# A change to a kernel

A Trainium2 kernel in raw Bass. Each change is traced through the code before it is run; then its result is given, and at the end why.

## The inputs

From the reference program:

~~~python
kernel_name = 'mk_metaformer_d1_conv_nhwc128_r2_3d5edc'
_drawn_inputs = setup_inputs
def setup_inputs(seed: int=0):
    np.random.seed(seed)
    _w = jnp.asarray
    def _rec_inputs():
        import jax
        import jax.numpy as jnp
        _gk = jax.random.key(seed)
        x = -0.0003972 + 0.9999 * jax.random.normal(jax.random.fold_in(_gk, 1), (1, 160, 160, 64), jnp.float32)
        return x
    x = _rec_inputs()
    def _L0_conv_setup():
        import jax, jax.numpy as jnp
        import numpy as np
        B, N, D, H, DH = (1, 160, 64, 4, 32)
        INNER = H * DH
        key = jax.random.key(seed)
        ks = jax.random.split(key, 7)
        sd = D ** (-0.5)
        return {'pairwise_repr': jax.random.normal(ks[0], (B, N, N, D), dtype=jnp.float32), 'mask': jnp.ones((B, N), dtype=bool), 'Wq': jax.random.normal(ks[1], (D, INNER), dtype=jnp.float32) * sd, 'Wk': jax.random.normal(ks[2], (D, INNER), dtype=jnp.float32) * sd, 'Wv': jax.random.normal(ks[3], (D, INNER), dtype=jnp.float32) * sd, 'Wg': jax.random.normal(ks[4], (D, INNER), dtype=jnp.float32) * sd, 'Wo': jax.random.normal(ks[5], (INNER, D), dtype=jnp.float32) * INNER ** (-0.5), 'Wb': jax.random.normal(ks[6], (D, H), dtype=jnp.float32) * sd}
    _L0_conv_all = _L0_conv_setup()
    _L0_conv_in = {k: v for k, v in _L0_conv_all.items() if k in ('mask', 'Wq', 'Wk', 'Wv', 'Wg', 'Wo', 'Wb')}
    del _L0_conv_all
    def _L0_ffn_setup():
        import jax, jax.numpy as jnp
        import numpy as np
        B, N, D, C, E, K = (8, 4096, 64, 64, 8, 2)
        key = jax.random.key(seed)
        k0, k1, k2 = jax.random.split(key, 3)
        x = jax.random.normal(k0, (B, N, D), dtype=jnp.float32)
        router_w = jax.random.normal(k1, (D, E), dtype=jnp.float32) * 0.05
        router_b = jnp.zeros((E,), dtype=jnp.float32)
        expert_w = jax.random.normal(k2, (E, D, C), dtype=jnp.float32) * (1.0 / np.sqrt(D))
        expert_b = jnp.zeros((E, C), dtype=jnp.float32)
        return {'x': x, 'router_w': router_w, 'router_b': router_b, 'expert_w': expert_w, 'expert_b': expert_b}
    _L0_ffn_all = _L0_ffn_setup()
    _L0_ffn_in = {k: v for k, v in _L0_ffn_all.items() if k in ('router_w', 'router_b', 'expert_w', 'expert_b')}
    del _L0_ffn_all
    return {'x': x, 'L0_conv_mask': _L0_conv_in['mask'], 'L0_conv_Wq': _L0_conv_in['Wq'], 'L0_conv_Wk': _L0_conv_in['Wk'], 'L0_conv_Wv': _L0_conv_in['Wv'], 'L0_conv_Wg': _L0_conv_in['Wg'], 'L0_conv_Wo': _L0_conv_in['Wo'], 'L0_conv_Wb': _L0_conv_in['Wb'], 'L0_ffn_router_w': _L0_ffn_in['router_w'], 'L0_ffn_router_b': _L0_ffn_in['router_b'], 'L0_ffn_expert_w': _L0_ffn_in['expert_w'], 'L0_ffn_expert_b': _L0_ffn_in['expert_b']}
def setup_inputs(seed=0):
    import zlib
    import numpy as np
    out = dict(_drawn_inputs(seed))
    spreads = {'L0_ffn_router_b': (0.0, 0.1), 'L0_ffn_expert_b': (0.0, 0.1)}
    factors = {}
    for name, (base, spread) in spreads.items():
        noise = np.random.default_rng([zlib.crc32(name.encode()), seed]).standard_normal(out[name].shape)
        drawn = base * np.exp(spread * noise) if base else spread * noise
        out[name] = jnp.asarray(drawn.astype(out[name].dtype))
    for name, factor in factors.items():
        out[name] = (out[name] * factor).astype(out[name].dtype)
    return out
~~~

## The kernel

This version passes the check below. Parts that the changes do not touch are left out, as marked.

~~~python
from contextlib import ExitStack
import concourse.bass as bass
from concourse import mybir
ALU = mybir.AluOpType
ACT = mybir.ActivationFunctionType
AX = mybir.AxisListType
F32 = mybir.dt.float32
F16 = mybir.dt.float16
P = 128
N = 160
D = 64
H = 4
DH = 32
E = 8
RG = 4
# ... lines 16 to 21 stand in the diff
UP = 16.0
SCALE = DH ** -0.5
EPS1, EPS2 = 1e-6, 1e-5
FAR = 1e30
ROOT_D = float(D) ** 0.5
def need(eng, sem, value):
    if isinstance(value, int) and value <= 0:
        return
    eng.wait_ge(sem, value)
def build(nc, x, WqT, WkT, Wv, Wg, Wo, Wb, router_w, router_b, expert_w, expert_b, mask, out):
    with ExitStack() as ctx:
        def sb(name, shape, dt=F32):
            return ctx.enter_context(nc.sbuf_tensor(name, shape, dt))
        def sem(name):
            return ctx.enter_context(nc.semaphore(name))
        ps_scores = [[ctx.enter_context(nc.psum_tensor(f"ps_scores{a}{b}", [P, 512], F32))
                      for b in range(2)] for a in range(2)]
        ps_y = ctx.enter_context(nc.psum_tensor("ps_y", [P, 512], F32))
        ps_pt = ctx.enter_context(nc.psum_tensor("ps_pt", [P, 512], F32))
# ... lines 41 to 58 stand in the diff
        eb_raw = sb("eb_raw", [P, T, D])
        eb_hi = sb("eb_hi", [P, T, D], F16)
        eb_diff = sb("eb_diff", [P, T, D])
        eb_sel = sb("eb_sel", [P, T, D], F16)
        is_lo = sb("is_lo", [P, 2])
        bias32 = sb("bias32", [P, NT, N])
# ... lines 65 to 83 stand in the diff
        v_main = [sb(f"v_main{a}", [P, RG, P]) for a in range(2)]
        v_bd = [sb(f"v_bd{a}", [P, RG, H, DH]) for a in range(2)]
        gate = [sb(f"gate{a}", [P, TG]) for a in range(2)]
# ... lines 87 to 98 left out
        x1 = [sb(f"x1_{a}", [P, T, D]) for a in range(2)]
# ... lines 100 to 108 left out
        add2 = [sb(f"add2{a}", [P, 2, D]) for a in range(2)]
        ymix = sb("ymix", [P, T, D])
# ... lines 111 to 125 stand in the diff
        rinv_done, pnm_done, pnr_done, tr_done = sem("rinv_done"), sem("pnm_done"), sem("pnr_done"), sem("tr_done")
        alpha_done, beta_done, ptm_done, ptb_done = sem("alpha_done"), sem("beta_done"), sem("ptm_done"), sem("ptb_done")
        v_done, v_evac, vr_done, vr_evac = sem("v_done"), sem("v_evac"), sem("vr_done"), sem("vr_evac")
        g_done, g_evac = sem("g_done"), sem("g_evac")
        av_done, og_done, ogh_done, ogl_done = sem("av_done"), sem("og_done"), sem("ogh_done"), sem("ogl_done")
        wo_done, x1_done = sem("wo_done"), sem("x1_done")
        ln2A, ln2P, ln2S, hi2_ready, lo2_ready = sem("ln2A"), sem("ln2P"), sem("ln2S"), sem("hi2_ready"), sem("lo2_ready")
        t2_done, xs2_done = sem("t2_done"), sem("xs2_done")
        rt_done, lg_done, rt_step, rt_exp = sem("rt_done"), sem("lg_done"), sem("rt_step"), sem("rt_exp")
# ... lines 135 to 137 left out
        res_stored = [sem(f"res_stored{a}") for a in range(2)]
        x_flat = x.rearrange("a r j d -> (a r j d)")
        out_flat = out.rearrange("a r j d -> (a r j d)")
        b_flat = b_dram.rearrange("r h j -> (r h j)")
        tokens = lambda flat, start: flat[bass.ds(start, TG * D)].rearrange("(p t d) -> p t d", p=P, t=T)
        KE = ctx.enter_context(nc.Block())
        def pairs_loop(eng, body, first, end):
            with eng.Fori(0, (end - first) // 2) as i:
                body(i * 2 + first, first % 2)
# ... lines 147 to 157 stand in the diff
            step(2, 0, (1, 1, 1, 0, 1))
            pairs_loop(eng, lambda n, a: step(n, a, (1, 1, 1, 1, 1)), 3, GROUPS - 1)
            step(GROUPS - 1, 1, (1, 1, 1, 1, 0))
            step(GROUPS, 0, (0, 1, 1, 1, 0))
            step(GROUPS + 1, 1, (0, 0, 1, 1, 0))
# ... lines 163 to 171 stand in the diff
                ld(w_raw[rows, V0:V0 + 128], Wv)
# ... lines 173 to 235 stand in the diff
                load_res(g, a)
                store(g - 4, a)
# ... lines 238 to 246 left out
        def _(pool):
# ... lines 248 to 252 left out
            pool.memset(eps2[:], D * EPS2).then_inc(const_ready, 1)
            pool.memset(c_stack[:], 0.0).then_inc(const_ready, 1)
            pool.memset(is_lo[:], 0.0).then_inc(const_ready, 1)
            for e in range(E):
                pool.memset(order[:, :, e], float(E - e)).then_inc(const_ready, 1)
            pool.wait_ge(const_ready, 16)
            pool.affine_select(out=ident[:], in_=ident[:], compare_op=ALU.not_equal, fill=1.0, base=0,
                               pattern=[[-1, P]], channel_multiplier=1).then_inc(const_ready, 1)
            pool.affine_select(out=is_lo[:, 0:1], in_=is_lo[:, 0:1], compare_op=ALU.is_gt, fill=1.0, base=80,
# ... lines 262 to 278 stand in the diff
                pool.wait_ge(rinv_done, 4 * g + r + 1)
                need(pool, beta_done, 4 * g + r - 1)
                pool.tensor_tensor(pn_main[a][:], probs[a][:, 0:H, 0:P],
                                   rinv[a][:, 0:H].unsqueeze(2).broadcast_to([P, H, P]), ALU.mult).then_inc(pnm_done, 1)
            def og_low(g, r):
                pool.wait_ge(ogh_done, 4 * g + r + 1)
                pool.tensor_tensor(og_lo[:, N * r:N * r + N], og[:, N * r:N * r + N], og_hi[:, N * r:N * r + N],
                                   ALU.subtract).then_inc(ogl_done, 1)
            def mix(g, t):
# ... lines 288 to 291 left out
                pool.tensor_tensor(add2[a][:], add1[a][:, 0:2, :], add1[a][:, 2:4, :], ALU.add).then_inc(mix_step, 1)
# ... lines 293 to 295 left out
                pool.tensor_tensor(ymix[:, t, :], add2[a][:, 0, :], add2[a][:, 1, :], ALU.add).then_inc(mix_step, 1)
            def step(n, a, do):
                att, wo, ex, fin, _ = do
                for r in range(RG):
# ... lines 300 to 306 stand in the diff
                    if r == 2 and fin: mix(n - 3, 3)
                    if r == 2 and fin: mix(n - 3, 4)
# ... lines 309 to 332 stand in the diff
                act.wait_ge(max_done, 8 * n + 2 * r + u + 1)
                need(act, pnm_done, 4 * n + r - 1)
                need(act, pnr_done, 2 * (4 * n + r - 1))
# ... lines 336 to 364 left out
            def tanh_gate(n, a, c):
                act.wait_ge(g_done, 2 * n + c + 1)
                need(act, og_done, 4 * (n - 1))
                act.activation(gate[a][:, CH * c:CH * c + CH], ps_m[:, 0:CH], ACT.Tanh,
                               scale=0.5 / UP).then_inc(g_evac, 1)
# ... lines 370 to 373 left out
            def router_exp(g):
                act.wait_ge(rt_step, 21 * g + 12)
                act.activation(rs[:, 5, :], rs[:, 4, :], ACT.Exp, scale=1.0 / UP).then_inc(rt_exp, 1)
            def keep_coef(g):
                act.wait_ge(ct_done, g + 1)
                act.activation(c_t[:], ps_m16[:, 0:P], ACT.Copy).then_inc(ct_evac, 1)
            def step(n, a, do):
                att, wo, ex, fin, more = do
                for r in range(RG):
                    g1, r1, on1 = back(n, r, 1, do)
                    g2, r2, on2 = back(n, r, 2, do)
# ... lines 385 to 391 stand in the diff
                    if r == 2 and more: y_high(n + 1, 0, 1)
                    if att: exp(n, r, 0)
                    if r == 2 and ex: keep_xs2(n - 2)
                    if on2: pt_alpha(g2, r2)
                    if r == 0 and att: y_high(n, 1, 1)
# ... lines 397 to 403 stand in the diff
                    if on3: og_high(g3, r3)
                    if r == 0 and att: tanh_gate(n, a, 1)
                    if r == 3 and ex: router_exp(n - 2)
# ... lines 407 to 410 left out
        def _(dve):
            made = [0]
            def prep(ins):
# ... lines 414 to 479 stand in the diff
                dve.wait_ge(s_done, i + 1)
                dve.tensor_reduce(negmax[a][:, k0:k1],
                                  ps_scores[a][u][:, 0:(k1 - k0) * N].rearrange("i (k j) -> i k j", j=N),
                                  AX.X, ALU.max, negate=True).then_inc(max_done, 1)
# ... lines 484 to 504 left out
            def gated(n, r, a):
# ... lines 506 to 509 left out
                dve.scalar_tensor_tensor(out=og[:, N * r:N * r + N], in0=gate[a][:, N * r:N * r + N], scalar=1.0,
                                         in1=ps_o[:, 0:N], op0=ALU.add, op1=ALU.mult).then_inc(og_done, 1)
            def keep_v_rest(n, a):
                dve.wait_ge(vr_done, n + 1)
                need(dve, av_done, 4 * (n - 1))
                dve.tensor_tensor(v_bd[a][:],
                                  ps_m[:, 0:RG * DH].rearrange("j (r e) -> j r e", r=RG).unsqueeze(2).broadcast_to([P, RG, H, DH]),
                                  headmask[:].unsqueeze(1).unsqueeze(3).broadcast_to([P, RG, H, DH]),
# ... lines 518 to 529 stand in the diff
                flat = coef[:].rearrange("p t e -> p (t e)")
                for k in steps:
                    if k == 0:
                        dve.wait_ge(rt_done, g + 1)
                        tt(L, ps_m[:, 0:T * E].rearrange("p (t e) -> p t e", t=T), rb[:], ALU.add).then_inc(lg_done, 1)
# ... lines 535 to 573 left out
            def finish(g, a):
# ... lines 575 to 579 left out
                dve.scalar_tensor_tensor(out=res[a][:], in0=yall[:], scalar=1.0 / UP, in1=x1[a][:],
                                         op0=ALU.mult, op1=ALU.add).then_inc(res_done, 1)
            def step(n, a, do):
                att, wo, ex, fin, more = do
                b = 1 - a
                for r in range(RG):
                    g1, r1, on1 = back(n, r, 1, do)
                    g2, r2, on2 = back(n, r, 2, do)
                    g3, r3, on3 = back(n, r, 3, do)
                    if att: row_max(n, r, 0)
# ... lines 590 to 596 stand in the diff
                    if r == 2 and more: y_low(n + 1, 0, 1)
                    if r == 3 and ex: route(n - 2, range(4, 7))
                    if att: row_max(n, r, 1)
                    if r == 0 and att: keep_v_rest(n, a)
                    if r == 1 and fin: weigh(n - 3, 2)
                    if r == 3 and ex: route(n - 2, range(7, 9))
                    if r == 3 and wo: attention_out(n - 1, b)
                    if r == 3 and ex: route(n - 2, range(9, 13))
# ... lines 605 to 611 stand in the diff
                    if r == 1 and more: y_low(n + 1, 0, 0)
                    if r == 2 and more: y_low(n + 1, 0, 3)
                    if r == 1 and fin: weigh(n - 3, 4)
                    if r == 2 and ex: route(n - 2, range(0, 1))
                    if r == 3 and ex: route(n - 2, range(13, 22))
                    if r == 3 and ex: weigh(n - 2, 0)
            for h in range(H):
                y_low(0, 0, h)
            run_steps(dve, step)
# ... lines 621 to 652 stand in the diff
                    pe.wait_ge(xs_loaded[a], 16 * g + 32 - 16 * a)
                need(pe, ylo_done, i)
                cols = xs[a][:, CH * c:CH * c + CH]
                mm(ps_y[:, 0:CH], lhsT=g_hi[:, h, :], rhs=cols, start=True, stop=False)
                mm(ps_y[:, 0:CH], lhsT=g_lo[:, h, :], rhs=cols, start=False, stop=True).then_inc(y_done, 1)
            def scores(n, r, u, a):
# ... lines 659 to 661 left out
                full, part = xs[a][:, N * r:N * r + N], xs_mask[a][:, N * r:N * r + N]
# ... lines 663 to 711 left out
            def project_v(n, a):
                take_m(v_evac, n + 1)
                for r in range(RG):
                    cols = xs[a][:, N * r:N * r + P]
                    mm(ps_m[:, P * r:P * r + P], lhsT=cols, rhs=w_hi[:, V0:V0 + P], start=True, stop=False)
                    last = mm(ps_m[:, P * r:P * r + P], lhsT=cols, rhs=w_lo[:, V0:V0 + P], start=False, stop=True)
                last.then_inc(v_done, 1)
            def project_v_rest(n, a):
                take_m(vr_evac, n + 1)
                for r in range(RG):
                    cols = xs[a][:, N * r + P:N * r + N]
                    for h in range(H):
                        o = ps_m[32 * h:32 * h + 32, DH * r:DH * r + DH]
                        mm(o, lhsT=cols, rhs=w_hi[:, V0 + DH * h:V0 + DH * h + DH], start=True, stop=False)
                        last = mm(o, lhsT=cols, rhs=w_lo[:, V0 + DH * h:V0 + DH * h + DH], start=False, stop=True)
                last.then_inc(vr_done, 1)
            def project_gate(n, a, c):
                take_m(g_evac, 2 * n + c + 1)
                cols = xs[a][:, CH * c:CH * c + CH]
                mm(ps_m[:, 0:CH], lhsT=w_hi[:, G0:G0 + P], rhs=cols, start=True, stop=False)
# ... lines 732 to 738 stand in the diff
                for t in range(T):
                    mm(ps_m[:, E * t:E * t + E], lhsT=xs2[:, t, :], rhs=w_hi[:, R0:R0 + E], start=True, stop=False)
                    last = mm(ps_m[:, E * t:E * t + E], lhsT=xs2[:, t, :], rhs=w_lo[:, R0:R0 + E], start=False, stop=True)
                last.then_inc(rt_done, 1)
            def project_out(g):
                take_m(x1_done, g + 1)
                pe.wait_ge(ogl_done, 4 * g + 4)
                for t in range(T):
# ... lines 747 to 749 left out
                    last = mm(o, lhsT=og_lo[:, t:TG:T], rhs=w_hi[:, O0:O0 + D], start=False, stop=True)
# ... lines 751 to 765 left out
            def step(n, a, do):
                att, wo, ex, fin, more = do
                b = 1 - a
                if not isinstance(n, int) or n >= 3: reader[:] = prod_done, 5 * (n - 3) + 1
                elif n == 2: reader[:] = x1_done, n - 1
                elif n == 1: reader[:] = g_evac, 2 * n
                for r in range(RG):
                    g2, r2, on2 = back(n, r, 2, do)
                    g3, r3, on3 = back(n, r, 3, do)
                    if att: scores(n, r, 0, a)
                    if r == 0 and att: project_v(n, a)
                    if r == 1 and fin: experts(n - 3, 1)
                    if r == 2 and fin: turn_coef(n - 3)
                    if r == 0 and att: y_of(n, 1, 0, a)
                    if r == 1 and att: y_of(n, 1, 3, a)
                    if r == 2 and more: y_of(n + 1, 0, 1, b)
                    if att: scores(n, r, 1, a)
                    if r == 0 and att: project_v_rest(n, a)
                    if r == 1 and fin: experts(n - 3, 2)
                    if r == 2 and ex: turn2(n - 2, a)
                    if r == 3 and wo: project_out(n - 1)
                    if on2: alpha(g2, r2)
                    if r == 0 and att: y_of(n, 1, 1, a)
                    if r == 2 and more: y_of(n + 1, 0, 2, b)
                    if on2: beta(g2, r2)
                    if r == 0 and att: project_gate(n, a, 0)
                    if r == 1 and fin: experts(n - 3, 3)
                    if r == 2 and fin: expert_bias(n - 3)
                    if on3: attend(g3, r3, a if r == 3 else b, on2)
                    if r == 0 and att: y_of(n, 1, 2, a)
                    if r == 1 and more: y_of(n + 1, 0, 0, b)
                    if r == 2 and more: y_of(n + 1, 0, 3, b)
                    if r == 0 and att: project_gate(n, a, 1)
                    if r == 1 and fin: experts(n - 3, 4)
                    if r == 2 and ex: router(n - 2)
                    if r == 3 and ex: experts(n - 2, 0)
# ... lines 802 to 825 left out
~~~

## The check

Each version is built for the chip and then run in the instruction-level simulator with its race detector on. The run must end, and the outputs must be finite and agree with the reference within bounds. A version can fail by a data race, a semaphore race, a deadlock, NaN or inf, wrong values, a read of memory that it has not written, or a refusal by the build. The simulator fills memory that was never written with NaN and refuses most reads of bytes that still belong to an earlier tile.

## Change 1, to the kernel above

~~~diff
--- before.py
+++ after.py
@@ -16,6 +16,8 @@
 TG = RG * N
 T = TG // P
 GROUPS = N // RG
+PAIRS = GROUPS // 2
+T2 = 2 * T
 REST = N - P
 CH = TG // 2
 NT = H + 1
@@ -41,18 +43,18 @@
         ps_o = ctx.enter_context(nc.psum_tensor("ps_o", [P, 512], F32))
         ps_m = ctx.enter_context(nc.psum_tensor("ps_m", [P, 512], F32))
         ps_m16 = ps_m[:].bitcast(F16)
+        turned16 = [[ps_m16, ps_pt[:].bitcast(F16)], [ps_scores[0][k][:].bitcast(F16) for k in range(2)]]
+        ps_bias = [ps_y, ps_o]
         ident = sb("ident", [P, P])
         ident16 = sb("ident16", [P, P], F16)
         headmask = sb("headmask", [P, H])
-        half = sb("half", [P, T])
-        eps1, eps2 = sb("eps1", [P, T]), sb("eps2", [P, T])
+        half = sb("half", [P, T2])
+        eps1, eps2 = sb("eps1", [P, T2]), sb("eps2", [P, T2])
         order = sb("order", [P, T, E])
         w_raw = sb("w_raw", [P, 844])
-        w_up = sb("w_up", [P, 844])
         w_hi = sb("w_hi", [P, 844], F16)
         w_lo = sb("w_lo", [P, 844], F16)
         qk_raw = sb("qk_raw", [P, 2, P])
-        g_up = sb("g_up", [P, H, P])
         g_hi = sb("g_hi", [P, H, P], F16)
         g_lo = sb("g_lo", [P, H, P], F16)
         rb = sb("rb", [P, T, E])
@@ -65,19 +67,20 @@
         bias_hi = sb("bias_hi", [P, NT, N], F16)
         bias_lo = sb("bias_lo", [P, NT, N], F16)
         V0, G0, X0, R0, B0, O0 = 0, 128, 256, 768, 776, 780
-        xin = [sb(f"xin{a}", [P, T, D]) for a in range(2)]
-        ln_s = [sb(f"ln_s{a}", [P, 4, T]) for a in range(2)]
-        xc = [sb(f"xc{a}", [P, T, D]) for a in range(2)]
-        sq = [sb(f"sq{a}", [P, T, D]) for a in range(2)]
-        xn = [sb(f"xn{a}", [P, T, D]) for a in range(2)]
-        hl = [sb(f"hl{a}", [P, T, 2, D], F16) for a in range(2)]
-        ln_v = [sb(f"ln_v{a}", [P, T]) for a in range(2)]
+        xin = [sb(f"xin{a}", [P, T2, D]) for a in range(2)]
+        ln_s = [sb(f"ln_s{a}", [P, 4, T2]) for a in range(2)]
+        xc = [sb(f"xc{a}", [P, T2, D]) for a in range(2)]
+        sq = [sb(f"sq{a}", [P, T2, D]) for a in range(2)]
+        xn = [sb(f"xn{a}", [P, T2, D]) for a in range(2)]
+        hl = [sb(f"hl{a}", [P, T2, 2, D], F16) for a in range(2)]
+        ln_v = [sb(f"ln_v{a}", [P, T2]) for a in range(2)]
+        xs_pair = [sb(f"xs_pair{a}", [P, 2 * TG], F16) for a in range(2)]
         xs_all = sb("xs_all", [P, GROUPS * TG], F16)
         wb = sb("wb", [P, 2, 32], F16)
         mask_u8 = sb("mask_u8", [P, N], mybir.dt.uint8)
         pen = sb("pen", [P, N])
         xs_mask = [sb(f"xs_mask{a}", [P, TG], F16) for a in range(2)]
-        b_stage = [sb(f"b_stage{a}", [P, N]) for a in range(2)]
+        b_stage = [sb(f"b_stage{a}", [P, 2, N]) for a in range(2)]
         xs = [sb(f"xs{a}", [P, TG], F16) for a in range(2)]
         y_hi = [sb(f"y_hi{c}", [P, H, CH], F16) for c in range(2)]
         y_lo = [sb(f"y_lo{c}", [P, H, CH], F16) for c in range(2)]
@@ -111,15 +114,15 @@
         yall = sb("yall", [P, T, D])
         res = [sb(f"res{a}", [P, T, D]) for a in range(2)]
         b_dram = nc.dram_tensor("bias_scratch", [N, 32, N], F32, kind="Internal").ap()
-        w_loaded, const_ready = sem("w_loaded"), sem("const_ready")
-        wprep, gprod_done, w_ready = sem("wprep"), sem("gprod_done"), sem("w_ready")
+        wb_loaded, w_loaded, const_ready = sem("wb_loaded"), sem("w_loaded"), sem("const_ready")
+        wprep, wb_ready, gprod_done, w_ready = sem("wprep"), sem("wb_ready"), sem("gprod_done"), sem("w_ready")
         x_loaded = [sem(f"x_loaded{a}") for a in range(2)]
         sq_done, sq2_done = sem("sq_done"), sem("sq2_done")
         lnA, lnP, lnS, hi_ready, lo_ready = sem("lnA"), sem("lnP"), sem("lnS"), sem("hi_ready"), sem("lo_ready")
         t1_done, xs_made, b_done, b_evac = sem("t1_done"), sem("xs_made"), sem("b_done"), sem("b_evac")
         xs_kept = [sem(f"xs_kept{a}") for a in range(2)]
         b_written = [sem(f"b_written{a}") for a in range(2)]
-        b_loaded, b_ready = sem("b_loaded"), sem("b_ready")
+        b_loaded, b_ready = [sem(f"b_loaded{k}") for k in range(2)], sem("b_ready")
         xs_loaded = [sem(f"xs_loaded{a}") for a in range(2)]
         y_done, yhi_done, ylo_done = sem("y_done"), sem("yhi_done"), sem("ylo_done")
         s_done, max_done, exp_done = sem("s_done"), sem("max_done"), sem("exp_done")
@@ -147,11 +150,11 @@
                 body(i * 2 + (first + 1), 1 - first % 2)
         N_CONST = 16 + 1 + 2
         def run_phase1(eng, step):
-            step(0, 0, 1, 0, 0)
-            step(1, 1, 1, 1, 0)
-            pairs_loop(eng, lambda n, a: step(n, a, 1, 1, 1), 2, GROUPS)
-            step(GROUPS, 0, 0, 1, 1)
-            step(GROUPS + 1, 1, 0, 0, 1)
+            for n in range(5):
+                step(n, n % 2, (1, n >= 1, n >= 2, n >= 3))
+            pairs_loop(eng, lambda n, a: step(n, a, (1, 1, 1, 1)), 5, PAIRS - 1)
+            for n in range(PAIRS - 1, PAIRS + 3):
+                step(n, n % 2, (n < PAIRS, n - 1 < PAIRS, n - 2 < PAIRS, n - 3 < PAIRS))
         def run_steps(eng, step):
             step(0, 0, (1, 0, 0, 0, 1))
             step(1, 1, (1, 1, 0, 0, 1))
@@ -163,9 +166,27 @@
             step(GROUPS + 2, 0, (0, 0, 0, 1, 0))
         def back(n, r, k, do):
             return (n, r - k, do[0]) if r >= k else (n - 1, r - k + RG, do[1])
-        N_WLOAD = 2 * 5 + 3 + T + 3 * T + 1
+        N_WLOAD = 2 * 4 + 3 + T + 3 * T + 1
         @KE.sync
         def _(sp):
+            def at(g, size):
+                return g * size if isinstance(g, int) else sp.snap(g * size)
+            def load_x(m, a):
+                start = at(m, 2 * TG * D)
+                need(sp, lnA, 3 * m - 3)
+                sp.dma_start(xin[a][:], x_flat[bass.ds(start, 2 * TG * D)].rearrange("(p t d) -> p t d", p=P, t=T2)).then_inc(x_loaded[a], 16)
+            def keep_xs(m, a):
+                start = at(m, 2 * TG)
+                sp.wait_ge(xs_made, m + 1)
+                sp.dma_start(xs_all[:, bass.ds(start, 2 * TG)], xs_pair[a][:]).then_inc(xs_kept[a], 16)
+            def store_bias(m, a):
+                start = at(m, 2 * P * N)
+                sp.wait_ge(b_evac, m + 1)
+                sp.dma_start(b_flat[bass.ds(start, 2 * P * N)].rearrange("(k p j) -> p k j", k=2, p=P), b_stage[a][:]).then_inc(b_written[a], 16)
+            for m in range(2):
+                load_x(m, m)
+            for half_ in range(2):
+                sp.dma_start(w_raw[64 * half_:64 * half_ + 64, B0:B0 + 4], Wb).then_inc(wb_loaded, 16)
             ld = lambda dst, src: sp.dma_start(dst, src).then_inc(w_loaded, 16)
             for half_ in range(2):
                 rows = slice(64 * half_, 64 * half_ + 64)
@@ -173,63 +194,57 @@
                 ld(w_raw[rows, G0:G0 + 128], Wg)
                 ld(w_raw[rows, X0:X0 + 512].rearrange("p (e c) -> p e c", e=E), expert_w.rearrange("e d c -> d e c"))
                 ld(w_raw[rows, R0:R0 + 8], router_w)
-                ld(w_raw[rows, B0:B0 + 4], Wb)
+            load_x(2, 0)
             ld(w_raw[:, O0:O0 + 64], Wo)
             ld(qk_raw[:, 0, :], WqT)
             ld(qk_raw[:, 1, :], WkT)
+            keep_xs(0, 0)
+            load_x(3, 1)
             for t in range(T):
                 ld(rb[:, t, :], router_b.rearrange("(a e) -> a e", a=1).broadcast_to([P, E]))
             ld(mask_u8[D:P, :], mask.broadcast_to([P - D, N]))
+            keep_xs(1, 1)
+            store_bias(0, 0)
+            load_x(4, 0)
             sp.wait_ge(const_ready, 1)
             for t in range(T):
                 for part in range(3):
                     ld(eb_raw[40 * part + 8 * t:40 * part + 8 * t + 8, t, :], expert_b)
-            def at(g, size):
-                return g * size if isinstance(g, int) else sp.snap(g * size)
-            def load_x(g, a):
-                start = at(g, TG * D)
-                need(sp, lnA, 3 * g - 3)
-                sp.dma_start(xin[a][:], tokens(x_flat, start)).then_inc(x_loaded[a], 16)
-            def keep_xs(g, a):
-                start = at(g, TG)
-                sp.wait_ge(xs_made, g + 1)
-                sp.dma_start(xs_all[:, bass.ds(start, TG)], xs[a][:]).then_inc(xs_kept[a], 16)
-            def store_bias(g, a):
-                start = at(g, P * N)
-                sp.wait_ge(b_evac, g + 1)
-                sp.dma_start(b_flat[bass.ds(start, P * N)].rearrange("(r j) -> r j", j=N), b_stage[a][:]).then_inc(b_written[a], 16)
-            for g in range(2):
-                load_x(g, g)
-            def phase1(g, a):
-                load_x(g + 2, a)
-                keep_xs(g, a)
-                store_bias(g, a)
-            pairs_loop(sp, phase1, 0, GROUPS - 2)
-            for a in range(2):
-                keep_xs(GROUPS - 2 + a, a)
-                store_bias(GROUPS - 2 + a, a)
-            for a in range(2):
-                sp.wait_ge(b_written[a], 16 * (GROUPS // 2))
-            sp.dma_start(bias32[:, 0:H, :], b_dram[0:P, 0:H, :]).then_inc(b_loaded, 16)
-            for h in range(H):
-                sp.dma_start(bias32[32 * h:32 * h + 32, H, :], b_dram[P:N, h, :]).then_inc(b_loaded, 16)
+            def phase1(n, a):
+                keep_xs(n - 2, a)
+                store_bias(n - 3, 1 - a)
+                load_x(n + 1, 1 - a)
+            pairs_loop(sp, lambda n, a: phase1(n, a), 4, PAIRS - 2)
+            phase1(PAIRS - 2, 0)
+            for n in range(PAIRS - 1, PAIRS + 3):
+                if n - 2 < PAIRS: keep_xs(n - 2, n % 2)
+                store_bias(n - 3, 1 - n % 2)
+                if n == PAIRS:
+                    for a in range(2):
+                        sp.wait_ge(b_written[a], 16 * (P // (2 * RG) // 2))
+                    sp.dma_start(bias32[:, 0:H, :], b_dram[0:P, 0:H, :]).then_inc(b_loaded[0], 16)
             def load_xs(g, a):
                 start = at(g, TG)
                 need(sp, s_done, 8 * (g - 1))
                 sp.dma_start(xs[a][:], xs_all[:, bass.ds(start, TG)]).then_inc(xs_loaded[a], 16)
                 sp.dma_start(xs_mask[a][0:D, :], xs_all[0:D, bass.ds(start, TG)]).then_inc(xs_loaded[a], 16)
+            load_xs(0, 0)
+            load_xs(1, 1)
+            for a in range(2):
+                sp.wait_ge(b_written[a], 16 * (PAIRS // 2))
+            for h in range(H):
+                sp.dma_start(bias32[32 * h:32 * h + 32, H, :], b_dram[P:N, h, :]).then_inc(b_loaded[1], 16)
             def load_res(g, a):
                 start = at(g, TG * D)
                 need(sp, x1_done, g - 1)
-                sp.dma_start(xin[a][:], tokens(x_flat, start)).then_inc(x_loaded[a], 16)
+                sp.dma_start(xin[a][:, 0:T], tokens(x_flat, start)).then_inc(x_loaded[a], 16)
             def store(g, a):
                 start = at(g, TG * D)
                 sp.wait_ge(res_done, g + 1)
                 sp.dma_start(tokens(out_flat, start), res[a][:]).then_inc(res_stored[a], 16)
             for a in range(2):
-                sp.wait_ge(xs_kept[a], 16 * (GROUPS // 2))
+                sp.wait_ge(xs_kept[a], 16 * (PAIRS // 2))
             for g in range(2):
-                load_xs(g, g)
                 load_res(g, g)
             def phase2(g, a):
                 load_xs(g, a)
@@ -262,17 +277,17 @@
                                pattern=[[0, 1]], channel_multiplier=-1).then_inc(const_ready, 1)
             pool.affine_select(out=is_lo[:, 1:2], in_=is_lo[:, 1:2], compare_op=ALU.is_ge, fill=1.0, base=-80,
                                pattern=[[0, 1]], channel_multiplier=1).then_inc(const_ready, 1)
-            def ln_scale(g, a, sums, step, eps, own):
+            def ln_scale(g, a, w, sums, step, eps, own):
                 pool.wait_ge(sums, g + 1)
-                pool.tensor_tensor(ln_v[a][:], ln_s[a][:, 2, :], eps[:], ALU.add).then_inc(own, 1)
+                pool.tensor_tensor(ln_v[a][:, 0:w], ln_s[a][:, 2, 0:w], eps[:, 0:w], ALU.add).then_inc(own, 1)
                 pool.wait_ge(own, 3 * g + 1)
-                pool.tensor_tensor(ln_s[a][:, 3, :], ln_v[a][:], half[:], ALU.pow).then_inc(own, 1)
+                pool.tensor_tensor(ln_s[a][:, 3, 0:w], ln_v[a][:, 0:w], half[:, 0:w], ALU.pow).then_inc(own, 1)
                 pool.wait_ge(own, 3 * g + 2)
                 need(pool, step, g - 1)
-                pool.tensor_tensor(xn[a][:], xc[a][:], ln_s[a][:, 3, :].unsqueeze(2).broadcast_to([P, T, D]),
+                pool.tensor_tensor(xn[a][:, 0:w], xc[a][:, 0:w], ln_s[a][:, 3, 0:w].unsqueeze(2).broadcast_to([P, w, D]),
                                    ALU.mult).then_inc(own, 1)
-            def phase1(n, a, g0, g1, g2):
-                if g1: ln_scale(n - 1, 1 - a, lnS, lo_ready, eps1, lnP)
+            def phase1(n, a, do):
+                if do[1]: ln_scale(n - 1, 1 - a, T2, lnS, lo_ready, eps1, lnP)
             run_phase1(pool, phase1)
             def norm_main(g, r):
                 a = r % 2
@@ -300,7 +315,7 @@
                     if wo: og_low(n - 1, r)
                     g1, r1, on = back(n, r, 1, do)
                     if on: norm_main(g1, r1)
-                    if r == 0 and ex: ln_scale(n - 2, a, ln2S, lo2_ready, eps2, ln2P)
+                    if r == 0 and ex: ln_scale(n - 2, a, T, ln2S, lo2_ready, eps2, ln2P)
                     if r == 0 and fin: mix(n - 3, 0)
                     if r == 1 and fin: mix(n - 3, 1)
                     if r == 1 and fin: mix(n - 3, 2)
@@ -309,24 +324,26 @@
             run_steps(pool, step)
         @KE.scalar
         def _(act):
-            def square(g, a, src_done, sums, own):
+            def square(g, a, w, src_done, sums, own):
                 act.wait_ge(src_done, 3 * g + 3)
                 need(act, sums, g - 1)
-                act.activation(sq[a][:], xc[a][:], ACT.Square).then_inc(own, 1)
-            def high(g, a, scaled, transposed, before, own):
+                act.activation(sq[a][:, 0:w], xc[a][:, 0:w], ACT.Square).then_inc(own, 1)
+            def high(g, a, w, scaled, transposed, own):
                 act.wait_ge(scaled, 3 * g + 3)
-                need(act, transposed, before)
-                act.activation(hl[a][:, :, 0, :], xn[a][:], ACT.Copy, scale=ROOT_D).then_inc(own, 1)
-            def make_xs(g, a):
-                act.wait_ge(t1_done, g + 1)
-                need(act, b_done, g)
-                need(act, xs_kept[a], 8 * g - 8 * a)
-                act.activation(xs[a][:].rearrange("c (p t) -> c t p", t=T),
-                               ps_m16[:, 0:TG].rearrange("c (t p) -> c t p", t=T), ACT.Copy).then_inc(xs_made, 1)
-            def phase1(n, a, g0, g1, g2):
-                if g0: square(n, a, lnA, lnS, sq_done)
-                if g2: make_xs(n - 2, a)
-                if g1: high(n - 1, 1 - a, lnP, t1_done, n - 2, hi_ready)
+                need(act, transposed, g - 1)
+                act.activation(hl[a][:, 0:w, 0, :], xn[a][:, 0:w], ACT.Copy, scale=ROOT_D).then_inc(own, 1)
+            def make_xs(m, a):
+                act.wait_ge(t1_done, m + 1)
+                need(act, b_done, m - 1)
+                need(act, xs_kept[a], 8 * m - 8 * a)
+                for k in range(2):
+                    i = act.activation(xs_pair[a][:].rearrange("c (p t) -> c t p", t=T2)[:, T * k:T * k + T],
+                                       turned16[a][k][:, 0:TG].rearrange("c (t p) -> c t p", t=T), ACT.Copy)
+                i.then_inc(xs_made, 1)
+            def phase1(n, a, do):
+                if do[2]: make_xs(n - 2, a)
+                if do[0]: square(n, a, T2, lnA, lnS, sq_done)
+                if do[1]: high(n - 1, 1 - a, T2, lnP, t1_done, hi_ready)
             run_phase1(act, phase1)
             def exp(n, r, u):
                 a, k0, k1 = r % 2, (0, 3)[u], (3, NT)[u]
@@ -385,7 +402,7 @@
                     g3, r3, on3 = back(n, r, 3, do)
                     if on1: exp(g1, r1, 1)
                     if r == 0 and att: keep_v(n, a)
-                    if r == 0 and ex: square(n - 2, a, ln2A, ln2S, sq2_done)
+                    if r == 0 and ex: square(n - 2, a, T, ln2A, ln2S, sq2_done)
                     if r == 2 and fin: keep_coef(n - 3)
                     if r == 0 and att: y_high(n, 1, 0)
                     if r == 1 and att: y_high(n, 1, 3)
@@ -397,7 +414,7 @@
                     if r == 2 and more: y_high(n + 1, 0, 2)
                     if on2: pt_beta(g2, r2)
                     if r == 0 and att: tanh_gate(n, a, 0)
-                    if r == 1 and ex: high(n - 2, a, ln2P, t2_done, n - 2, hi2_ready)
+                    if r == 1 and ex: high(n - 2, a, T, ln2P, t2_done, hi2_ready)
                     if r == 0 and att: y_high(n, 1, 2)
                     if r == 1 and more: y_high(n + 1, 0, 0)
                     if r == 2 and more: y_high(n + 1, 0, 3)
@@ -414,66 +431,78 @@
                 ins.then_inc(wprep, 1)
                 made[0] += 1
                 dve.wait_ge(wprep, made[0])
+            for c in range(2):
+                prep(dve.memset(y_lo[c][D:P, :, :], 32768.0))
+            prep(dve.memset(wb[:], 0.0))
             dve.wait_ge(const_ready, N_CONST)
-            dve.wait_ge(w_loaded, 16 * N_WLOAD)
-            prep(dve.tensor_copy(ident16[:], ident[:]))
             for h in range(H):
                 prep(dve.memset(headmask[32 * h:32 * h + 32, h:h + 1], 1.0 / UP))
-            prep(dve.tensor_scalar(w_up[:], w_raw[:], UP, None, ALU.mult))
-            prep(dve.tensor_copy(w_hi[:], w_up[:]))
-            prep(dve.tensor_tensor(w_lo[:], w_up[:], w_hi[:], ALU.subtract))
-            prep(dve.memset(wb[:], 0.0))
-            prep(dve.tensor_copy(wb[:, 0, 0:H], w_hi[:, B0:B0 + H]))
-            prep(dve.tensor_copy(wb[:, 1, 0:H], w_lo[:, B0:B0 + H]))
-            dve.wait_ge(gprod_done, 1)
-            for h in range(H):
-                prep(dve.tensor_scalar(g_up[:, h, :], ps_scores[h // 2][h % 2][:, 0:P], SCALE * UP, None, ALU.mult))
-            prep(dve.tensor_copy(g_hi[:], g_up[:]))
-            prep(dve.tensor_tensor(g_lo[:], g_up[:], g_hi[:], ALU.subtract))
+            prep(dve.tensor_copy(ident16[:], ident[:]))
+            dve.wait_ge(wb_loaded, 32)
+            prep(dve.tensor_scalar(wb[:, 0, 0:H], w_raw[:, B0:B0 + H], UP, None, ALU.mult))
+            prep(dve.scalar_tensor_tensor(out=wb[:, 1, 0:H], in0=w_raw[:, B0:B0 + H], scalar=UP, in1=wb[:, 0, 0:H],
+                                          op0=ALU.mult, op1=ALU.subtract))
+            dve.nop().then_inc(wb_ready, 1)
+            def total(g, a, w, src, own):
+                dve.tensor_reduce(ln_s[a][:, 0, 0:w], src[a][:, 0:w], AX.X, ALU.add).then_inc(own, 1)
+            def mean(g, a, w, own):
+                dve.wait_ge(own, 3 * g + 1)
+                dve.tensor_scalar(ln_s[a][:, 1, 0:w], ln_s[a][:, 0, 0:w], -1.0 / D, None, ALU.mult).then_inc(own, 1)
+            def center(g, a, w, src, own, used_by_square, used_by_scale):
+                dve.wait_ge(own, 3 * g + 2)
+                need(dve, used_by_square, g - 1)
+                need(dve, used_by_scale, 3 * (g - 1))
+                dve.tensor_tensor(xc[a][:, 0:w], src[a][:, 0:w], ln_s[a][:, 1, 0:w].unsqueeze(2).broadcast_to([P, w, D]),
+                                  ALU.add).then_inc(own, 1)
+            def sum_squares(g, a, w, squared, scaled, own):
+                dve.wait_ge(squared, g + 1)
+                need(dve, scaled, 3 * (g - 1))
+                dve.tensor_reduce(ln_s[a][:, 2, 0:w], sq[a][:, 0:w], AX.X, ALU.add).then_inc(own, 1)
+            def low(g, a, w, high_done, own):
+                dve.wait_ge(high_done, g + 1)
+                dve.scalar_tensor_tensor(out=hl[a][:, 0:w, 1, :], in0=xn[a][:, 0:w], scalar=ROOT_D, in1=hl[a][:, 0:w, 0, :],
+                                         op0=ALU.mult, op1=ALU.subtract).then_inc(own, 1)
+            def phase1(n, a, do):
+                if do[0]:
+                    dve.wait_ge(x_loaded[a], 8 * n + 16 - 8 * a)
+                    total(n, a, T2, xin, lnA)
+                if do[1]: sum_squares(n - 1, 1 - a, T2, sq_done, lnP, lnS)
+                if do[0]: mean(n, a, T2, lnA)
+                if do[2]: low(n - 2, a, T2, hi_ready, lo_ready)
+                if do[0]: center(n, a, T2, xin, lnA, sq_done, lnP)
+                if do[3]:
+                    dve.wait_ge(b_done, n - 2)
+                    need(dve, b_written[1 - a], 8 * (n - 3) - 8 * (1 - a))
+                    dve.tensor_scalar(b_stage[1 - a][:], ps_bias[1 - a][:, 0:2 * N].rearrange("p (k j) -> p k j", k=2),
+                                      1.0 / UP, None, ALU.mult).then_inc(b_evac, 1)
+            run_phase1(dve, phase1)
+            dve.wait_ge(w_loaded, 16 * N_WLOAD)
+            prep(dve.tensor_scalar(w_hi[:, 0:B0], w_raw[:, 0:B0], UP, None, ALU.mult))
+            prep(dve.tensor_scalar(w_hi[:, O0:O0 + D], w_raw[:, O0:O0 + D], UP, None, ALU.mult))
+            prep(dve.scalar_tensor_tensor(out=w_lo[:, 0:B0], in0=w_raw[:, 0:B0], scalar=UP, in1=w_hi[:, 0:B0],
+                                          op0=ALU.mult, op1=ALU.subtract))
+            prep(dve.scalar_tensor_tensor(out=w_lo[:, O0:O0 + D], in0=w_raw[:, O0:O0 + D], scalar=UP, in1=w_hi[:, O0:O0 + D],
+                                          op0=ALU.mult, op1=ALU.subtract))
+            dve.wait_ge(gprod_done, H)
+            g_of = ps_scores[1][0][:].rearrange("p (h c) -> p h c", h=H)
+            prep(dve.tensor_scalar(g_hi[:], g_of, SCALE * UP, None, ALU.mult))
+            prep(dve.scalar_tensor_tensor(out=g_lo[:], in0=g_of, scalar=SCALE * UP, in1=g_hi[:], op0=ALU.mult, op1=ALU.subtract))
+            prep(dve.tensor_scalar(pen[D:P, :], mask_u8[D:P, :], -1.0, 65504.0, ALU.add, ALU.mult))
+            for a in range(2):
+                prep(dve.tensor_copy(xs_mask[a][D:P, :].rearrange("p (r j) -> p r j", r=RG),
+                                     pen[D:P, :].unsqueeze(1).broadcast_to([P - D, RG, N])))
+            dve.nop().then_inc(w_ready, 1)
             prep(dve.tensor_scalar(rb[:], rb[:], UP, None, ALU.mult))
-            prep(dve.tensor_scalar(eb_raw[:], eb_raw[:], UP, None, ALU.mult))
-            prep(dve.tensor_copy(eb_hi[:], eb_raw[:]))
-            prep(dve.tensor_tensor(eb_diff[:], eb_raw[:], eb_hi[:], ALU.subtract))
+            prep(dve.tensor_scalar(eb_hi[:], eb_raw[:], UP, None, ALU.mult))
+            prep(dve.scalar_tensor_tensor(out=eb_diff[:], in0=eb_raw[:], scalar=UP, in1=eb_hi[:], op0=ALU.mult, op1=ALU.subtract))
             prep(dve.tensor_scalar(eb_diff[:], eb_diff[:], is_lo[:, 0:1], None, ALU.mult))
             prep(dve.scalar_tensor_tensor(out=eb_sel[:], in0=eb_hi[:], scalar=is_lo[:, 1:2], in1=eb_diff[:],
                                           op0=ALU.mult, op1=ALU.add))
-            prep(dve.tensor_scalar(pen[D:P, :], mask_u8[D:P, :], -1.0, 65504.0, ALU.add, ALU.mult))
-            for a in range(2):
-                for r in range(RG):
-                    prep(dve.tensor_copy(xs_mask[a][D:P, N * r:N * r + N], pen[D:P, :]))
-                prep(dve.memset(y_lo[a][D:P, :, :], 32768.0))
-            dve.nop().then_inc(w_ready, 1)
-            def center(g, a, src, own, used_by_square, used_by_scale):
-                dve.tensor_reduce(ln_s[a][:, 0, :], src[a][:], AX.X, ALU.add).then_inc(own, 1)
-                dve.wait_ge(own, 3 * g + 1)
-                dve.tensor_scalar(ln_s[a][:, 1, :], ln_s[a][:, 0, :], -1.0 / D, None, ALU.mult).then_inc(own, 1)
-                dve.wait_ge(own, 3 * g + 2)
-                need(dve, used_by_square, g - 1)
-                need(dve, used_by_scale, 3 * (g - 1))
-                dve.tensor_tensor(xc[a][:], src[a][:], ln_s[a][:, 1, :].unsqueeze(2).broadcast_to([P, T, D]),
-                                  ALU.add).then_inc(own, 1)
-            def sum_squares(g, a, squared, scaled, own):
-                dve.wait_ge(squared, g + 1)
-                need(dve, scaled, 3 * (g - 1))
-                dve.tensor_reduce(ln_s[a][:, 2, :], sq[a][:], AX.X, ALU.add).then_inc(own, 1)
-            def low(g, a, high_done, own):
-                dve.wait_ge(high_done, g + 1)
-                dve.scalar_tensor_tensor(out=hl[a][:, :, 1, :], in0=xn[a][:], scalar=ROOT_D, in1=hl[a][:, :, 0, :],
-                                         op0=ALU.mult, op1=ALU.subtract).then_inc(own, 1)
-            def phase1(n, a, g0, g1, g2):
-                if g2: low(n - 2, a, hi_ready, lo_ready)
-                if g1: sum_squares(n - 1, 1 - a, sq_done, lnP, lnS)
-                if g0:
-                    dve.wait_ge(x_loaded[a], 8 * n + 16 - 8 * a)
-                    center(n, a, xin, lnA, sq_done, lnP)
-                if g2:
-                    dve.wait_ge(b_done, n - 1)
-                    need(dve, b_written[a], 8 * (n - 2) - 8 * a)
-                    dve.tensor_scalar(b_stage[a][:], ps_y[:, 0:N], 1.0 / UP, None, ALU.mult).then_inc(b_evac, 1)
-            run_phase1(dve, phase1)
-            dve.wait_ge(b_loaded, 16 * 5)
-            prep(dve.tensor_copy(bias_hi[:], bias32[:]))
-            dve.tensor_tensor(bias_lo[:], bias32[:], bias_hi[:], ALU.subtract).then_inc(b_ready, 1)
+            for k, part in enumerate((slice(0, H), slice(H, NT))):
+                dve.wait_ge(b_loaded[k], (16, 16 * H)[k])
+                prep(dve.tensor_copy(bias_hi[:, part], bias32[:, part]))
+                prep(dve.tensor_tensor(bias_lo[:, part], bias32[:, part], bias_hi[:, part], ALU.subtract))
+            dve.nop().then_inc(b_ready, 1)
             def row_max(n, r, u):
                 a, k0, k1 = r % 2, (0, 3)[u], (3, NT)[u]
                 i = 8 * n + 2 * r + u
@@ -518,12 +547,14 @@
                                   ALU.mult).then_inc(vr_evac, 1)
             def attention_out(g, a):
                 dve.wait_ge(wo_done, g + 1)
-                dve.wait_ge(x_loaded[a], 8 * GROUPS + 8 * g + 16 - 8 * a)
+                dve.wait_ge(x_loaded[a], 4 * GROUPS + 8 * g + 16 - 8 * a)
                 need(dve, res_done, g - 1)
                 dve.scalar_tensor_tensor(out=x1[a][:], in0=ps_m[:, 0:T * D].rearrange("p (t d) -> p t d", t=T),
-                                         scalar=0.5 / UP, in1=xin[a][:], op0=ALU.mult, op1=ALU.add).then_inc(x1_done, 1)
+                                         scalar=0.5 / UP, in1=xin[a][:, 0:T], op0=ALU.mult, op1=ALU.add).then_inc(x1_done, 1)
                 dve.wait_ge(x1_done, g + 1)
-                center(g, a, x1, ln2A, sq2_done, ln2P)
+                total(g, a, T, x1, ln2A)
+                mean(g, a, T, ln2A)
+                center(g, a, T, x1, ln2A, sq2_done, ln2P)
             wide = lambda v: v.unsqueeze(2).broadcast_to([P, T, E])
             def route(g, steps):
                 L, tt, red = lg[:], dve.tensor_tensor, dve.tensor_reduce
@@ -590,7 +621,7 @@
                     if r == 1 and fin: weigh(n - 3, 1)
                     if r == 3 and ex: route(n - 2, range(1, 4))
                     if on1: norm_rest(g1, r1)
-                    if r == 0 and ex: sum_squares(n - 2, a, sq2_done, ln2P, ln2S)
+                    if r == 0 and ex: sum_squares(n - 2, a, T, sq2_done, ln2P, ln2S)
                     if on2: turn_rest(g2, r2)
                     if r == 0 and att: y_low(n, 1, 0)
                     if r == 1 and att: y_low(n, 1, 3)
@@ -605,7 +636,7 @@
                     if r == 0 and att: y_low(n, 1, 1)
                     if r == 2 and more: y_low(n + 1, 0, 2)
                     if r == 1 and fin: weigh(n - 3, 3)
-                    if r == 1 and ex: low(n - 2, a, hi2_ready, lo2_ready)
+                    if r == 1 and ex: low(n - 2, a, T, hi2_ready, lo2_ready)
                     if r == 2 and fin: finish(n - 3, b)
                     if on3: gated(g3, r3, a if r == 3 else b)
                     if r == 0 and att: y_low(n, 1, 2)
@@ -621,32 +652,35 @@
         @KE.tensor
         def _(pe):
             mm = pe.matmul
-            pe.wait_ge(const_ready, N_CONST)
+            def turn(slabs, a, banks):
+                for t in range(slabs):
+                    last = pe.transpose(banks[t // T][:, P * (t % T):P * (t % T) + P],
+                                        hl[a][:, t, :, :].rearrange("p s d -> p (s d)"), ident16[:])
+                return last
+            def bias_of(m, a):
+                need(pe, b_evac, m - 1)
+                pe.wait_ge(xs_made, m + 1)
+                for k in range(2):
+                    for r in range(RG):
+                        cols = xs_pair[a][:, N * (RG * k + r):N * (RG * k + r) + N]
+                        o = ps_bias[a][32 * r:32 * r + 32, N * k:N * k + N]
+                        mm(o, lhsT=wb[:, 0, :], rhs=cols, start=True, stop=False)
+                        last = mm(o, lhsT=wb[:, 1, :], rhs=cols, start=False, stop=True)
+                last.then_inc(b_done, 1)
+            def phase1(n, a, do):
+                if do[3]: bias_of(n - 3, 1 - a)
+                if do[2]:
+                    need(pe, xs_made, n - 3)
+                    pe.wait_ge(lo_ready, n - 1)
+                    turn(T2, a, turned16[a]).then_inc(t1_done, 1)
+            pe.wait_ge(wb_ready, 1)
+            run_phase1(pe, phase1)
             pe.wait_ge(w_loaded, 16 * N_WLOAD)
             for h in range(H):
-                last = mm(ps_scores[h // 2][h % 2][:, 0:P], lhsT=qk_raw[32 * h:32 * h + 32, 0, :],
-                          rhs=qk_raw[32 * h:32 * h + 32, 1, :], start=True, stop=True)
-            last.then_inc(gprod_done, 1)
+                need(pe, gprod_done, h)
+                mm(ps_scores[1][0][:, P * h:P * h + P], lhsT=qk_raw[32 * h:32 * h + 32, 0, :],
+                   rhs=qk_raw[32 * h:32 * h + 32, 1, :], start=True, stop=True).then_inc(gprod_done, 1)
             pe.wait_ge(w_ready, 1)
-            def turn(g, a, split, done):
-                pe.wait_ge(split, g + 1)
-                for t in range(T):
-                    last = pe.transpose(ps_m16[:, P * t:P * t + P], hl[a][:, t, :, :].rearrange("p s d -> p (s d)"), ident16[:])
-                last.then_inc(done, 1)
-            def bias_of(g, a):
-                need(pe, b_evac, g)
-                pe.wait_ge(xs_made, g + 1)
-                for r in range(RG):
-                    cols = xs[a][:, N * r:N * r + N]
-                    mm(ps_y[32 * r:32 * r + 32, 0:N], lhsT=wb[:, 0, :], rhs=cols, start=True, stop=False)
-                    last = mm(ps_y[32 * r:32 * r + 32, 0:N], lhsT=wb[:, 1, :], rhs=cols, start=False, stop=True)
-                last.then_inc(b_done, 1)
-            def phase1(n, a, g0, g1, g2):
-                if g2:
-                    need(pe, xs_made, n - 2)
-                    turn(n - 2, a, lo_ready, t1_done)
-                    bias_of(n - 2, a)
-            run_phase1(pe, phase1)
             def y_of(g, c, h, a):
                 i = 8 * g + 4 * c + h
                 if c == 0 and h == 0:
@@ -732,7 +766,8 @@
                 mm(ps_m[:, 0:CH], lhsT=w_lo[:, G0:G0 + P], rhs=cols, start=False, stop=True).then_inc(g_done, 1)
             def turn2(g, a):
                 take_m(xs2_done, g + 1)
-                turn(g, a, lo2_ready, t2_done)
+                pe.wait_ge(lo2_ready, g + 1)
+                turn(T, a, [ps_m16]).then_inc(t2_done, 1)
             def router(g):
                 take_m(lg_done, g + 1)
                 pe.wait_ge(xs2_done, g + 1)
~~~

### Trace

1. The diff, hunk by hunk.
 - Constants: `PAIRS` = 20, `T2` = 10.
 - PSUM views: `turned16` (ps_m and ps_pt; ps_scores[0][0] and [0][1]), `ps_bias` (ps_y, ps_o). `w_up` and `g_up` go. LayerNorm tiles widen to 10 slabs; `xs_pair` is new; `b_stage` doubles.
 - Semaphores: `wb_loaded`, `wb_ready`, a list `b_loaded`.
 - `run_phase1`: 20 pairs over four stages.
 - sync: loads reordered, stores per pair, bias32 in two parts, `load_xs` moved earlier.
 - Pool, ACT, DVE: width `w`; `center` split in three; weight preparation moved behind phase 1.
 - PE: `turn` over two banks, bias one stage later, G products in one bank.

2. Trip counts. Static steps are n = 0..4. The loop from 5 to 19 makes 7 double trips, n = 5..18, and its first body has a = 1, which is 5 % 2. Then n = 19..22 carry flags (1,1,1,1), (0,1,1,1), (0,0,1,1), (0,0,0,1). Every stage sees pairs 0..19 once. On sync, keeps are 0, 1, then 2..15, 16, and 17..19; stores are 0, then 1..14, 15, and 16..19; loads are 0..4, then 5..18, and 19. All three are complete.

3. Layout. `(p t d)` with t = 10 puts token 10p+t in slab t. `make_xs` writes view `c (p t) -> c t p`, slabs 5k..5k+4 from bank k, so column 10p+t is that token. Each bank holds 640 fp16 columns of 1024. The bias takes columns `N * (RG * k + r)`, at most 1280. Its output spans 320 fp32 of 512. Storing `(k p j) -> p k j` gives row 128k+p, which is 4 r-rows of 32. These agree.

4. Does the start of phase 1 deadlock on sync? `load_x(2)` needs lnA >= 3, `center(0)` in DVE step 0, which needs const_ready, `wb_loaded` 32 and x 0; the wb loads precede it. `keep_xs(0)` needs make_xs(0), hence low(0) in DVE step 2, whose `total(2)` needs the load just issued. `load_x(3)` follows, before DVE step 3. `keep_xs(1)` and `store_bias(0)` need only steps up to 3, and `load_x(4)` comes before step 4. In the loop, `load_x(n+1)` waits on evacuation n-3 at the end of DVE step n, which needs x n, issued one trip earlier. No cycle forms.

5. Cross-engine loop inside step n. DVE `sum_squares(n-1)` waits sq_done n; ACT squares n-1 in its step n-1 after center(n-1). DVE `low(n-2)` waits hi_ready n-1, from ACT step n-1. PE `turn` for n-2 waits lo_ready n-1. ACT `make_xs(n-2)` stands first in ACT step n and waits for that turn; DVE's `center(n)` needs only sq_done n-1 and lnP 3(n-1), both from step n-1. Progress holds.

6. Slot reuse. For hl, `need(act, transposed, g - 1)` counts turns 0..g-2, the slot's last reader. For xc, sq_done >= g-1 and lnP >= 3(g-1) cover g-2. For xs_pair, `need(act, b_done, m - 1)` and xs_kept 8m-8a (16 at m = 2) cover both readers. A turned bank waits xs_made >= n-3, so pair n-4 has been read. A bias bank waits b_evac >= m-1, so pair m-2 has been read. Splitting `center` keeps the lnA counts 3n+1 and 3n+2.

7. Two ACT copies share one `xs_made` increment, on the second. Can the first still be reading? The Trainium skill on PSUM calls the ScalarE queue strict FIFO, and the increment is attached to the later engine instruction, so the earlier one is ahead of it. This rests on in-order completion of ACT, and a small doubt remains.

8. PSUM collisions. Transposes of pair n-2 use banks of parity n; ACT at that time reads the other parity or waits. Bias matmuls use ps_y or ps_o, DVE the other, or the same after b_done. Groups in one quadrant are sequential (k = 0 closes before k = 1), so a cleared bit costs nothing.

9. The G products now share ps_scores[1][0] with row tiles 0, 32, 64, 96. The Trainium skill on PSUM says different row tiles must not access one bank together. `need(pe, gprod_done, h)` makes each product wait for the previous. start=True clears bits, not data. DVE waits `gprod_done` H, and each instruction takes one PSUM input.

10. Shared DMA semaphores. At n = 20 sync waits b_written >= 128 with stores 16 and 17 already issued, nine per semaphore. Could early completions of the ninth fill the count? Evacuation 16 waits `8 * (n - 3) - 8 * (1 - a)` = 128 on b_written[0], and evacuation 17 waits 128 on b_written[1]; both come before those stores. So eight had landed first. Pairs 0..15 are rows 0..127, what bias32 reads. The rest waits 160.

11. `load_xs(0)` and `load_xs(1)` now precede the xs_kept waits, reading columns 0..1279, all pair 0. make_xs(2) waited xs_kept[0] >= 16, and sync's `keep_xs(2)` waited xs_made 3. The write has therefore landed.

12. Counts. w_loaded: 8 + 3 + 5 + 15 + 1 matches `2 * 4 + 3 + T + 3 * T + 1`. wb: two loads, 32. b_loaded: 16 and 64. x_loaded in phase 2: ten pair loads make 160 = `4 * GROUPS`, so g = 0 waits 176.

13. Moved preparation. w_hi skips columns 776..779, read by nobody now that wb is made from w_raw. ident16 and wb precede `wb_ready`, which PE awaits. eb_sel and rb now follow w_ready; eb_sel is finished (each `prep` waits) before the `b_ready` nop and all DVE steps, and expert_bias needs coefficients those steps produce. bias32's two parts are both converted before b_ready. The scaled eb_diff keeps the same fp32 value, as UP is a power of two.

14. Handover to phase 2. PE's last bias_of waited xs_made 20, freeing ps_m, ps_pt and the score banks. ps_y and ps_o: `store_bias(19)` waits b_evac 20 before load_xs, whose xs_loaded PE awaits. xin is rewritten by load_res after that same wait. hl[0] and hl[1] were turned before make_xs(18) and make_xs(19), on ACT itself.

15. Space. Growth is about 19 KiB per partition less 5.3 KiB for w_up and g_up. The total is not formable because tiles are left out; the printed ones, xs_all at 50 KiB the largest, leave wide room.

16. Weighing. No fault was found. The riskiest new access is sync's early read of b_dram with later stores in flight, closed by `need(dve, b_written[1 - a], ...)`. Next is the early load_xs, closed by `need(act, xs_kept[a], 8 * m - 8 * a)`. The forecast is a pass, with residual doubt on ACT completion order and left-out lines.

Verdict before the run: it passes the check (chance of passing: 84 in 100).

### Result

The version passed the check.

## Why change 1 passed

A near version failed with a data race:

~~~text
PsumBankConflict: PSUM bank conflict (core 0): PE WRITE(ps_scores10) and the earlier PE WRITE(ps_scores10) both use PSUM bank 2, partitions 0-31, and nothing orders them: the earlier instruction is PE instruction #521 and engine PE is only synchronized with PE instructions through #504. PSUM collision: two Tensor Engine matmuls from different row tiles (stationary operands at SBUF partitions 0 and 32, tiling mode 32x128) write the same PSUM bank quadrant (partitions 0-127 and 0-127) without ordering. The PE array runs different row tiles of one tiling mode concurrently; on trn2 this is NRT error 1004 (PSUM_COLLISION) at 4 or more fp32 columns per matmul and silently wrong sums at 1-2 columns [cut]
~~~

From that version to this one:

~~~diff
--- before.py
+++ after.py
@@ -484,5 +484,5 @@
             prep(dve.scalar_tensor_tensor(out=w_lo[:, O0:O0 + D], in0=w_raw[:, O0:O0 + D], scalar=UP, in1=w_hi[:, O0:O0 + D],
                                           op0=ALU.mult, op1=ALU.subtract))
-            dve.wait_ge(gprod_done, 1)
+            dve.wait_ge(gprod_done, H)
             g_of = ps_scores[1][0][:].rearrange("p (h c) -> p h c", h=H)
             prep(dve.tensor_scalar(g_hi[:], g_of, SCALE * UP, None, ALU.mult))
@@ -678,7 +678,7 @@
             pe.wait_ge(w_loaded, 16 * N_WLOAD)
             for h in range(H):
-                last = mm(ps_scores[1][0][:, P * h:P * h + P], lhsT=qk_raw[32 * h:32 * h + 32, 0, :],
-                          rhs=qk_raw[32 * h:32 * h + 32, 1, :], start=True, stop=True)
-            last.then_inc(gprod_done, 1)
+                need(pe, gprod_done, h)
+                mm(ps_scores[1][0][:, P * h:P * h + P], lhsT=qk_raw[32 * h:32 * h + 32, 0, :],
+                   rhs=qk_raw[32 * h:32 * h + 32, 1, :], start=True, stop=True).then_inc(gprod_done, 1)
             pe.wait_ge(w_ready, 1)
             def y_of(g, c, h, a):
~~~

The easiest place to break was the G product. The passing kernel wrote each head to its own bank, `ps_scores[h // 2][h % 2][:, 0:P]`; the change packs all four into `ps_scores[1][0][:, P * h:P * h + P]`. Their stationary operands `qk_raw[32 * h:32 * h + 32, 0, :]` start at partitions 0, 32, 64 and 96, so they are four different row tiles writing one bank in all quadrants, at disjoint columns.

The deciding rule is on the PSUM skill page and in the message: different row tiles may not access one bank at the same time, and software must order them. Issue order on PE is not enough.

The line that holds is `need(pe, gprod_done, h)`, with `.then_inc(gprod_done, 1)` on every product: product h waits for h completions, and DVE waits for `H`, which is 4.

The near version had no wait between products and one increment on the last. Its message names two PE writes to ps_scores10, stationary operands at SBUF partitions 0 and 32, nothing ordering them: evidently the first two heads. The message puts this on trn2 at error 1004 for 4 or more columns; each product has 128. No chip run is shown.

The trace in hindsight. The forecast was right, and step 9 decided it: it named the four row tiles, the shared bank and the wait that separates them. Step 5 is off in one detail: `sq_done` n-1 counts the square of pair n-2, which ACT makes in step n-2 and not in step n-1; it comes earlier, so the conclusion holds. Recounted: 8 + 3 + 5 + 15 + 1 = 32 loads; x_loaded for the first residual is 4 * 40 + 16 = 176; 16 pairs cover rows 0 to 127, eight stores per semaphore, 128. The pass settles, for the simulator, step 7's doubt about two ACT copies under one increment; the chip side rests on the FIFO wording. Step 15 gave no total because tiles are left out; the build accepted the space. Step 14's bank handover rests partly on phase 2 lines left out.

To carry over. When matmuls of one tiling mode whose stationary operands start at different 32-partition rows are moved from separate PSUM banks into one bank and quadrant, check that a wait for the previous one's completion or an explicit drain stands before each, even at disjoint columns, and that the reader's wait counts every increment.
